# A change to a kernel

A Trainium2 kernel in Tile. Each change is traced through the code before it is run; then its result is given, and at the end why.

## The inputs

From the reference program:

~~~python
kernel_name = 'mk_xattn_ffn_d2_seqx_r8_12bbb5'
~~~

The reference program's inputs, by name, type and shape:

~~~text
x: float32 [4, 512, 128]
ctx_1024: float32 [4, 32, 128]
L0_xattn_ln_m_g: float32 [128]
L0_xattn_ln_m_b: float32 [128]
L0_xattn_ln_l_g: float32 [128]
L0_xattn_ln_l_b: float32 [128]
L0_xattn_Wq: float32 [128, 1024]
L0_xattn_Wkv: float32 [128, 2048]
L0_xattn_Wout: float32 [1024, 128]
L0_ffn_router_w: float32 [128, 8]
L0_ffn_router_b: float32 [8]
L0_ffn_w1: float32 [8, 128, 1024]
L0_ffn_w2: float32 [8, 512, 128]
L1_xattn_w_q: float32 [128, 128]
L1_xattn_w_kv: float32 [128, 16]
L1_xattn_w_concat: float32 [128, 128]
L1_ffn_Wr: float32 [128, 8]
L1_ffn_Wg: float32 [8, 128, 256]
L1_ffn_Wu: float32 [8, 128, 256]
L1_ffn_Wd: float32 [8, 256, 128]
~~~

## The kernel

This version passes the check below. Parts that the changes do not touch are left out, as marked.

~~~python
from contextlib import ExitStack
import numpy as np
import concourse.bass as bass
import concourse.tile as tile
from concourse import mybir
from concourse._compat import with_exitstack
F32 = mybir.dt.float32
F32R = mybir.dt.float32r
I32 = mybir.dt.int32
AF = mybir.ActivationFunctionType
ALU = mybir.AluOpType
AX = mybir.AxisListType
PSUM = bass.MemoryType.PSUM
DRAM = bass.MemoryType.DRAM
B, S, D = 4, 512, 128
# ... lines 16 to 21 stand in the diff
_C = {}
# ... lines 23 to 29 stand in the diff
C_N, C_A = _n, _C["sel"].start
def const_array():
    c = np.zeros((128, C_N), np.float32)
    p = np.arange(128)
    c[:, _C["id"]] = np.eye(128)
    c[:, _C["one"]] = 1.0
    c[:, _C["u"]] = p[:, None] < p[None, :]
    c[0, _C["e0"]] = 1.0
    c[64, _C["e64"]] = 1.0
    for h in range(4):
# ... lines 40 to 48 stand in the diff
    ctx, tc, x, ctx_in, lmg, lmb, llg, llb, Wq, Wkv, Wout, rw, rb, w1, w2,
    wq1, wkv1, wcat, Wr, Wg, Wu, Wd, cst_in, out,
):
    nc = tc.nc
    E = ctx.enter_context
    ET = mybir.EngineType
    pass
    one = E(tc.tile_pool(name="one", bufs=1))
    p2 = E(tc.tile_pool(name="p2", bufs=2))
    dr = E(tc.tile_pool(name="dr", bufs=1, space=DRAM))
    psS = E(tc.tile_pool(name="psS", bufs=3, space=PSUM))
    psC = E(tc.tile_pool(name="psC", bufs=2, space=PSUM))
    psV = E(tc.tile_pool(name="psV", bufs=1, space=PSUM))
    psM = E(tc.tile_pool(name="psM", bufs=2, space=PSUM))
# ... lines 63 to 65 left out
    def fbank():
        return bank(*fill[0])
    now = [0]
    todo = {}
    def at(hs, f, *args):
        assert hs >= now[0]
        todo.setdefault(hs, []).append((lambda: f(*args)) if args else f)
    def later(k, f, *args):
        at(now[0] + k, f, *args)
    def tick():
        q = todo.get(now[0], [])
        while q:
            q.pop(0)()
        todo.pop(now[0], None)
        now[0] += 1
    def drain():
        while todo:
            tick()
    def mm(out, lhsT, rhs, start=True, stop=True):
        return nc.tensor.matmul(out, lhsT, rhs, start=start, stop=stop)
    def mm3(out, lhs, rhs, start=True, stop=True, key=None):
        ins = mm(out, lhs[0], rhs[0], start, False)
        if key:
            held(ins, key)
        mm(out, lhs[0], rhs[1], False, False)
        mm(out, lhs[1], rhs[0], False, stop)
    def sub_hi(eng, lo, full, hi):
        eng.tensor_tensor(lo, full, hi.bitcast(F32), ALU.subtract)
    def dup(dst, src):
        nc.sync.dma_start(dst.bitcast(F32), src.bitcast(F32))
    mark = {}
    def held(ins, key):
        tc.add_manual_dep(
            ins.ins, mark[key].ins.name,
            mybir.DependencyInfo(mybir.DependencyClass.Sync, mybir.DependencyReason.DATA), reason="kept off the start",
        )
    def pin(ins):
        if "exp" in mark:
# ... lines 104 to 109 stand in the diff
            t = p2.tile([128, NT, 6], F32, name="ln_st", tag="ln_st")
            mv = p2.tile([128, NT, 2], F32, name="ln_mv", tag="ln_mv")
            for i in range(n):
                nc.vector.bn_stats(t[:, i, :], src[:, i, :])
            for i in range(n):
                nc.vector.bn_aggr(mv[:, i, :], t[:, i, :])
            ve = p2.tile([128, NT], F32, name="ln_ve", tag="ln_ve")
            if twice:
# ... lines 118 to 126 stand in the diff
                ins = nc.vector.tensor_scalar(
                    dst[:, i, :], src[:, i, :], mv[:, i, 0:1], rs[:, i : i + 1],
                    ALU.subtract, ALU.mult,
                )
                if i == 0:
                    pin(ins)
        return stats, apply
    def transposed(z):
        ps = fbank()
        for i in range(NT):
            nc.tensor.transpose(ps[:, i * 128 : (i + 1) * 128], z[:, i, :], ident)
        return ps
    xs = one.tile([128, B * NT, 128], F32, name="xs")
    cst = one.tile([128, C_A], F32, name="cst")
    def load_x(b):
        ld = nc.sync.dma_start(xs[:, b * NT : (b + 1) * NT, :], x[b].rearrange("(t p) d -> p t d", p=128))
        if b:
            held(ld, "third")
    cx = one.tile([128, NT, 128], F32, name="cx", tag="rec")[:, 0:1, :]
# ... lines 146 to 153 stand in the diff
    for i, p in enumerate((llg, llb, lmg, lmb)):
        (nc.sync if i < 2 else nc.gpsimd).dma_start(gb[:, i : i + 1], p.rearrange("(p o) -> p o", o=1))
    rws = one.tile([128, NE], F32, name="rws")
    rbs = one.tile([128, NE], F32, name="rbs")
    wrs = one.tile([128, NE], F32, name="wrs")
    wo = one.tile([128, 8, 128], F32, name="wo", tag="wo")
    selm = one.tile([128, 128], F32R, name="selm")
    wp = one.tile([128, 6144], F32R, name="wp", tag="wp")
    whi = wp[:, 0:3072].rearrange("p (i c) -> p i c", i=3)
# ... lines 163 to 165 left out
    big = one.tile([128, NS * 4096], F32R, name="big")
    stk = big.rearrange("p (s k i c) -> p s k i c", s=NS, k=4, i=2)
    RA, RB, LA, LB = ([stk[:, s, k] for s in range(NS)] for k in range(4))
    Ahi = one.tile([128, B, H, CK], F32R, name="Ahi")
    Alo = one.tile([128, B, H, CK], F32R, name="Alo")
    vcz = [one.tile([128, H, DH], F32, name=f"vcz{i}") for i in range(2)]
    vcd = dr.tile([B, CK, H, DH], F32, name="vcd")
    dens = [dr.tile([4, 512], F32, name=f"den{i}") for i in range(2)]
    with tc.tile_pool(name="raw", bufs=1) as raw:
# ... lines 175 to 178 left out
        nc.sync.dma_start(cst[:, 128:], cst_in[:, 128:C_A])
        for v in vcz:
            nc.gpsimd.memset(v, 0.0)
        def split_w(i, c, eng, key=None):
            ins = nc.scalar.copy(whi[:, i, c], wraw[:, i, c])
            if key:
                held(ins, key)
            sub_hi(eng, wlo[:, i, c], wraw[:, i, c], whi[:, i, c])
        lat, V, mcx = {}, {}, {}
        def prep_batch(b):
            z = one.tile([128, NT, 128], F32, name="lnz", tag="lnz")
            n1 = layer_norm(z, xs[:, b * NT : (b + 1) * NT, :], NT, True)
# ... lines 191 to 193 left out
            def ev():
                hi = p2.tile([128, 512], F32R, name="lathi", tag="lathi")
                lo = p2.tile([128, 512], F32R, name="latlo", tag="latlo")
                ins = nc.scalar.activation(hi, st["ps"], AF.Identity, bias=gb[:, 1:2], scale=gb[:, 0:1])
                mark.setdefault("lat", ins)
                st["lf"] = one.tile([128, 512], F32, name="latf", tag="latf")
                nc.vector.tensor_scalar(st["lf"], st["ps"], gb[:, 0:1], gb[:, 1:2], ALU.mult, ALU.add)
                lat[b] = (hi, lo)
            def lo_():
                hi, lo = lat[b]
                sub_hi(nc.vector, lo, st["lf"], hi)
            return [n1[0], n1[1], tr, ev, lo_]
        def proj_q(b, pr):
            s = (b * 8 + pr) % NS
            sl = slice(pr * 128, pr * 128 + 128)
            ra, rb_ = RA[s], RB[s]
            ps = bank(psM, "m")
            mm3(ps, (Wt[0][0][:, sl], Wt[0][1][:, sl]), lat[b])
            nc.scalar.copy(ra[0:64, 0, :], ps[0:64, :])
            ins = (nc.scalar.copy if b + pr else nc.vector.tensor_copy)(ra[64:128, 1, :], ps[64:128, :])
            mark.setdefault("proj", ins)
            dup(ra[64:128, 0, :], ra[0:64, 0, :])
            dup(ra[0:64, 1, :], ra[64:128, 1, :])
            def lo():
                sub_hi(nc.vector, rb_[0:64, 0, :], ps[0:64, :], ra[0:64, 0, :])
                sub_hi(nc.vector, rb_[64:128, 1, :], ps[64:128, :], ra[64:128, 1, :])
            later(1, lo)
        def proj_k(b, pr):
# ... lines 222 to 230 left out
            def lo():
# ... lines 232 to 234 left out
        def proj_v(b, g, hh):
# ... lines 236 to 240 left out
            for i in range(2):
                ts = slice((hh * 2 + i) * 128, (hh * 2 + i) * 128 + 128)
# ... lines 243 to 257 left out
        def prep_ctx():
            cn = raw.tile([128, 1, 128], F32, name="cn")
# ... lines 260 to 330 left out
        def coarse(b, pr):
# ... lines 332 to 344 left out
            def g1():
# ... lines 346 to 348 left out
                ins = nc.scalar.copy(mT, ps[0:8, 0:128])
# ... lines 350 to 359 left out
        acc, osb, P4, half, psvs = {}, {}, {}, {}, {}
        def s_tile(b, pr, i, kt):
# ... lines 362 to 367 left out
            P = pP.tile([128, 512], F32, name="P", tag="P")
            mark["exp"] = nc.scalar.activation(P, ps, AF.Exp, scale=DH ** -0.5)
            return P
        def ctx_tile(b, g):
# ... lines 372 to 377 left out
            P = p2.tile([128, 512], F32, name="P4", tag="P4")
# ... lines 379 to 385 left out
                a = pA.tile([128, 512], F32, name="acc", tag="acc")
# ... lines 387 to 415 left out
        def den(b, g):
# ... lines 417 to 419 left out
            r = one.tile([128, 512], F32, name="rec", tag="rec")
# ... lines 421 to 439 left out
            later(9, mul, 1)
        def outproj(b, g):
            ps = fbank()
            for t in range(NT):
                for pp in range(2):
                    o = osb[(b, g * 2 + pp)]
                    mm(ps[:, t * 128 : t * 128 + 128], o[:, t * 128 : t * 128 + 128], wo[:, g * 2 + pp, :],
                       pp == 0, pp == 1)
            xt = xs[:, b * NT : (b + 1) * NT, :].rearrange("p t d -> p (t d)")
            later(1, lambda: nc.vector.tensor_tensor(xt, ps, xt, ALU.add))
        c0, c1, v0, v1 = slice(0, 128), slice(128, 1024), slice(0, 256), slice(256, 1024)
# ... lines 451 to 465 left out
        drain()
        proj_q(0, 0)
        cfs[4]()
        sraw = one.tile([128, 512], F32, name="sraw", tag="rec")[:, 0 : C_N - C_A]
        held(nc.sync.dma_start(sraw, cst_in[:, C_A:]), "lat")
        for d, a in ((wo, Wout.rearrange("(p r) d -> r p d", r=128)), (rws, rw), (rbs, rb.partition_broadcast(128)), (wrs, Wr)):
            held(nc.sync.dma_start(d, a), "lat")
        cs = {k: sraw[:, v.start - C_A : v.stop - C_A] for k, v in _C.items() if v.start >= C_A}
        def stacks(k):
            cp = nc.scalar.copy if k else nc.vector.tensor_copy
            fs = (
                cp(stk[0:64, k, 3, 1, :], bc(cs["e0"][0:64], [64, 512])),
                cp(stk[64:65, k, 3, 0, :], bc(cs["e64"][64:65], [1, 512])),
                nc.scalar.copy(stk[0:64, k, 1, 1, :], bc(cs["e64"][0:64], [64, 512])),
            )
            for f in fs:
                if k:
                    held(f, "proj")
        stacks(0)
        fs = coarse(0, 0)
        for f in fs[:-2] + ctx_max(0, 0, 4) + fs[-2:]:
            f()
        drain()
        cfs[5]()
        cfs[6]()
        c1, c2 = slice(128, 256), slice(256, 1024)
# ... lines 492 to 496 left out
        nc.vector.tensor_copy(selm, cs["sel"])
        for i in (1, 0):
            split_w(i, c2, nc.gpsimd, "proj")
        cfs[7](range(1, B))
        for k in range(1, NS):
            stacks(k)
        prep_vctx(cpar)
    pO = E(tc.tile_pool(name="pO", bufs=4))
    pP = E(tc.tile_pool(name="pP", bufs=10))
# ... lines 506 to 534 stand in the diff
                for t in range(NT):
                    mm(ps[:, t * NE : t * NE + NE], st["zT"][:, t * 128 : t * 128 + 128], self.w)
                i = self.bs.index(b) * NT
                dst = self.lg[:, i : i + NT, :]
                pl = ps[:, 0 : NT * NE].rearrange("p (t e) -> p t e", e=NE)
                if self.bias is None:
                    nc.vector.tensor_copy(dst, pl)
                else:
                    nc.vector.tensor_tensor(dst, pl, bc(self.bias[:, None, :], [128, NT, NE]), ALU.add)
            return [s, a, tr, lg]
        def top(self, src):
            n = self.n
            desc = bc(cst[:, None, _C["desc"]], [128, n, NE])
            m = sm.tile([128, n, 1], F32, name="mx", tag="mx", bufs=2)
            nc.vector.tensor_reduce(m[:, :, 0], src, AX.X, ALU.max)
            q = sm.tile([128, n, NE], F32, name="q", tag="q", bufs=2)
            nc.vector.tensor_tensor(q, src, bc(m, [128, n, NE]), ALU.is_equal)
            nc.vector.tensor_tensor(q, q, desc, ALU.mult)
            k = sm.tile([128, n, 1], F32, name="k", tag="k", bufs=2)
            nc.vector.tensor_reduce(k[:, :, 0], q, AX.X, ALU.max)
            O = sm.tile([128, n, NE], F32, name="O", tag="O", bufs=2)
            nc.vector.tensor_tensor(O, q, bc(k, [128, n, NE]), ALU.is_equal)
            return m, O
        def choose(self):
            n, lg = self.n, self.lg
            m1, O1 = self.top(lg)
            self.Os = [O1]
            if self.topk == 1:
                ex = sm.tile([128, n, NE], F32, name="ex", tag="q", bufs=2)
                nc.vector.tensor_tensor(ex, lg, bc(m1, [128, n, NE]), ALU.subtract)
                nc.scalar.activation(ex, ex, AF.Exp)
                self.ex = ex
                self.Ot = O1
            else:
                l2 = sm.tile([128, n, NE], F32, name="l2", tag="l2")
                nc.vector.scalar_tensor_tensor(l2, O1, -3.0e38, lg, ALU.mult, ALU.add)
                m2, O2 = self.top(l2)
                self.Os.append(O2)
                d = sm.tile([128, n], F32, name="dl", tag="dl")
                nc.vector.tensor_tensor(d, m2[:, :, 0], m1[:, :, 0], ALU.subtract)
                nc.scalar.activation(d, d, AF.Exp)
                self.ex = d
# ... lines 577 to 597 stand in the diff
                s = sm.tile([128, n], F32, name="ws", tag="ws")
                nc.vector.tensor_reduce(s, self.ex, AX.X, ALU.add)
                w = one.tile([128, n], F32, name=f"w{self.key}")
                nc.vector.reciprocal(w, s)
                self.wts = [w]
            else:
                s = sm.tile([128, n], F32, name="ws", tag="ws")
                nc.vector.tensor_scalar(s, self.ex, 1.0, None, ALU.add)
                wa = one.tile([128, n], F32, name=f"wa{self.key}")
                wb = one.tile([128, n], F32, name=f"wb{self.key}")
                nc.vector.reciprocal(wa, s)
                nc.vector.tensor_tensor(wb, wa, self.ex, ALU.mult)
# ... lines 610 to 663 stand in the diff
        def regs():
            _, v = nc.values_load_multi_w_load_instructions(
                r.ti[0:1, :], engines=[mybir.EngineType.PE], min_val=0, max_val=NE - 1,
                skip_runtime_bounds_check_because="the expert number is clamped to 0..7 where it is computed",
# ... lines 668 to 685 stand in the diff
            ps = bank(psM, "m")
            nc.tensor.transpose(ps[:, 0:128], xt[j // LD][:, j % LD, :], ident)
            xx = p2.tile([128, 4, 128], F32R, name="xx", tag="P4")
            xh, xl = xx[:, 0], xx[:, 1]
            nc.scalar.copy(xh, ps[:, 0:128])
            sub_hi(nc.vector, xl, ps[:, 0:128], xh)
            xT[j] = (xh, xl)
        def Hs(j):
            if j >= r.ntl:
                return
            e, xx = es[j], xT.pop(j)
            h = [bank(psS, "s") for _ in range(nch // 2)]
            for c, ps in enumerate(h):
# ... lines 699 to 701 left out
            th = pP.tile([128, 512], F32, name="th", tag="P")[:, 0:F]
            nc.scalar.activation(th, a, AF.Tanh, scale=0.5)
            nc.vector.scalar_tensor_tensor(th, th, 1.0, a, ALU.add, ALU.mult)
            nc.vector.scalar_tensor_tensor(th, th, 0.5, g, ALU.mult, ALU.mult)
            act[j] = th
        def T(j):
            if not 0 <= j < r.ntl:
# ... lines 709 to 712 left out
                nc.tensor.transpose(ps[:, c * 128 : c * 128 + 128], th[:, c * 128 : c * 128 + 128], ident)
            aTs[j] = aT = pP.tile([128, 512], F32, name="aT", tag="P")[:, 0:F]
            nc.scalar.copy(aT, ps[:, 0:F])
        def Y(j):
            if not 0 <= j < r.ntl:
                return
            aT = aTs.pop(j)
            py = bank(psV, "v")
            for c in range(nch):
# ... lines 722 to 755 stand in the diff
    m16 = bc(cst[:, _C["m16"]][:, :, None], [128, H, CK])
    def prep_l1():
# ... lines 758 to 764 stand in the diff
            nc.sync.dma_start(st["wk"], wkv1)
            nc.sync.dma_start(st["wc"], wcat)
        def b_():
            ps = fbank()
            nc.tensor.transpose(ps[:, 0:128], st["cx"], ident)
            nc.tensor.transpose(ps[:, 128:256], st["wq"], ident)
            st["cT"] = one.tile([128, 512], F32, name="cT1", tag="rec")
            nc.scalar.copy(st["cT"][:, 0:256], ps[:, 0:256])
            wt = st["cT"][:, 256:512].rearrange("p (i h c) -> p i h c", i=2, c=8)
            for i in range(2):
                nc.vector.tensor_copy(wt[:, i], bc(st["wk"][:, None, i * 8 : i * 8 + 8], [128, 16, 8]))
        def c():
            ps = fbank()
            for i in range(2):
                mm(ps[:, i * 128 : i * 128 + 128], st["cT"][:, 256 + i * 128 : 384 + i * 128], st["cT"][:, 0:128])
            kv = one.tile([128, 512], F32, name="kv1", tag="latf")[:, 0:256]
            nc.scalar.copy(kv, ps[:, 0:256])
            st["kv"] = kv.rearrange("p (a b k) -> p a b k", a=2, b=B)
        fs += [a, None, b_, None, c, None]
        def d(b, i):
            bd = pA.tile([128, H, CK], F32, name="bd", tag="acc")
            nc.vector.tensor_tensor(bd, bc(st["kv"][:, i, b, None, :], [128, H, CK]), m16, ALU.mult)
            st[("bd", i, b)] = bd
        def e(b):
            ps = fbank()
            mm(ps, st["cT"][:, 128:256], st[("bd", 0, b)].rearrange("p h k -> p (h k)"))
            nc.scalar.copy(Mh[:, b], ps)
            sub_hi(nc.vector, Ml[:, b], ps, Mh[:, b])
        def f(b):
            ps = fbank()
            bd = st[("bd", 1, b)]
            for j in range(4):
                mm(ps[:, j * 128 : j * 128 + 128], bd[:, j * 4 : j * 4 + 4, :].rearrange("p h k -> p (h k)"), st["wc"])
            nc.scalar.copy(VW[b], ps)
        for b in range(B):
            fs += [lambda b=b: d(b, 0), lambda b=b: d(b, 1), lambda b=b: e(b), lambda b=b: f(b)]
        return fs
    def attn1_prep(b):
        st = {}
        z = pA.tile([128, NT, 128], F32, name="z1", tag="acc")
        s, a = layer_norm(z, xs[:, b * NT : (b + 1) * NT, :], NT)
        def tr():
            st["ps"] = transposed(z)
            zh = p2.tile([128, 512], F32R, name="zh", tag="lathi")
            nc.scalar.copy(zh, st["ps"])
            zl = p2.tile([128, 512], F32R, name="zl", tag="latlo")
# ... lines 811 to 813 left out
    def attn1_tile(st, b, t):
        ts = slice(t * 128, t * 128 + 128)
        q = {}
        def s():
            q["s"] = fbank()
            mm3(q["s"], (st["z"][0][:, ts], st["z"][1][:, ts]), (Mh[:, b], Ml[:, b]))
        def mx():
            s3 = q["s"].rearrange("p (h k) -> p h k", k=CK)
            q["m"] = sm.tile([128, H, 1], F32, name="mx1", tag="mx1", bufs=2)
            nc.vector.tensor_reduce(q["m"][:, :, 0], s3, AX.X, ALU.max)
            q["P"] = pA.tile([128, H, CK], F32, name="P1", tag="acc")
            nc.vector.tensor_tensor(q["P"], s3, bc(q["m"], [128, H, CK]), ALU.subtract)
            nc.scalar.activation(q["P"], q["P"], AF.Exp, scale=8.0 ** -0.5)
        def su():
            d = sm.tile([128, H, 1], F32, name="sm1", tag="sm1", bufs=2)
            nc.vector.tensor_reduce(d[:, :, 0], q["P"], AX.X, ALU.add)
            rc = sm.tile([128, H, 1], F32, name="rc1", tag="rc1", bufs=2)
            nc.vector.reciprocal(rc, d)
            nc.gpsimd.tensor_tensor(q["P"], q["P"], bc(rc, [128, H, CK]), ALU.mult)
        def tr():
# ... lines 834 to 837 left out
            q["T"] = pA.tile([128, 512], F32, name="PT", tag="acc")
            nc.scalar.copy(q["T"], ps)
        def o():
# ... lines 841 to 843 left out
            xt = xs[:, b * NT + t, :]
# ... lines 845 to 869 left out
    def gu_load():
        v = [p2.tile([128, NT, 256], F32, name=f"gu{i}", tag="V").rearrange("p a c -> p (a c)") for i in range(2)]
        v.append(one.tile([128, 8, 128], F32, name="gu2", tag="wo").rearrange("p a c -> p (a c)"))
        r = [p2.tile([128, 512], F32, name=f"gu{i}", tag="R") for i in (3, 4)]
        we["g"] = [v[e // 2][:, e % 2 * 512 : e % 2 * 512 + 512] for e in range(6)] + r
        for e in range(NE):
            nc.scalar.dma_start(we["g"][e][:, 0:256], Wg[e])
            nc.scalar.dma_start(we["g"][e][:, 256:512], Wu[e])
# ... lines 878 to 880 left out
    def wcol(n, o):
        return lambda e, c: big[:, bass.ds(e * n + o + c * 512, 512)]
    def wdn(n, o):
        return lambda e, c: we["t"][:, bass.ds(e * n + o + c * 128, 128)]
# ... lines 885 to 892 left out
    drain()
    r0 = [Route(f"0{i}", bs, rws, rbs, 1) for i, bs in enumerate(GROUPS)]
    def run_at(h, fs, step=1):
        for i, f in enumerate(fs):
            if f is not None:
                at(h + i * step, f)
        return h + len(fs) * step
    def at_list(h, ks, fs):
        for k, f in zip(ks, fs):
            at(h + k, f)
    pend = []
    base = now[0]
    def slot(u):
        cur, nx, nx2, pv, pv2 = U(u), U(u + 1), U(u + 2), U(u - 1), U(u - 2)
        h0 = base + u * 16
        if pv2:
            at(h0 + 4, outproj, *pv2)
        if pv:
            at(h0 + 8, den, *pv)
        if u == 0:
            for i, pr in enumerate((1, 2, 3)):
                at(h0 + i * 3, proj_q, 0, pr)
                at(h0 + i * 3 + 1, proj_k, 0, pr)
                for k, f in enumerate(coarse(0, pr)):
                    at(h0 + 3 + k // 4 if i == 0 else h0 + 3 + i * 4 + k // 2, f)
            at(h0 + 5, proj_v, 0, 1, 0)
            at(h0 + 14, proj_v, 0, 1, 1)
        elif nx:
            b, g = nx
            at(h0 + 0, proj_q, b, g * 2 + 1)
            at(h0 + 1, proj_k, b, g * 2 + 1)
            for h, f in zip((0, 1, 2, 2, 3, 3, 4, 5, 5, 6), coarse(b, g * 2)):
                at(h0 + h, f)
            for h, f in zip((6, 7, 8, 9, 9, 10, 11, 12, 12, 13), coarse(b, g * 2 + 1)):
                at(h0 + h, f)
            at(h0 + 3, proj_v, b, g, 0)
            at(h0 + 14, proj_v, b, g, 1)
            if g == 0:
                at(h0 + 6, load_vcz, b)
        if nx2:
            b, g = nx2
            if g == 3 and b + 1 < B:
                at(h0 + 8, load_x, b + 1)
            if g == 0:
                for h, f in zip((0, 5, 6, 7, 8), prep_batch(b)):
                    at(h0 + h, f)
                for h, f in zip((11, 13, 14, 15), ctx_max(b)):
# ... lines 940 to 962 stand in the diff
            at(h0, space)
            for e in range(6):
                at(h0 + e, w1_load, e)
            for e in range(4):
                at(h0 + 3 + e * 3, w1_split, e, nc.vector)
            at(h0 + 6, w1_load, 6)
            at(h0 + 9, w1_load, 7)
            at(h0 + 12, w2_load, 0)
            at(h0 + 14, w2_load, 2)
        b, g = units[u]
        for n in range(8):
# ... lines 974 to 978 left out
            pend.append((b, pr, kt, Ps))
            tick()
            if len(pend) > 1:
                av(*pend.pop(0))
            tick()
    while pend:
        av(*pend.pop(0))
    fill[0] = (psC, "c")
    mark.pop("exp")
    h = now[0]
    at(h, den, *units[15])
    at(h + 3, outproj, *units[14])
    at(h + 11, outproj, *units[15])
    for e in range(4, 8):
        w1_split(e, nc.vector)
        if e % 2:
# ... lines 995 to 1007 stand in the diff
                for k, f in attn1_tile(st, b, t):
# ... lines 1009 to 1053 stand in the diff
    "L0_ffn_w2", "L1_xattn_w_q", "L1_xattn_w_kv", "L1_xattn_w_concat", "L1_ffn_Wr", "L1_ffn_Wg",
    "L1_ffn_Wu", "L1_ffn_Wd",
]
def kernel(**inputs):
    import concourse.bacc as _bacc
    from concourse.bass_utils import run_bass_kernel_spmd as _run
    nc = _bacc.Bacc("TRN2", target_bir_lowering=False, num_devices=1)
    arrays, args = {}, []
    for name in _INS:
        a = np.ascontiguousarray(inputs[name])
        arrays[f"in_{name}_dram"] = a
        args.append(nc.dram_tensor(f"in_{name}_dram", a.shape, mybir.dt.from_np(a.dtype), kind="ExternalInput").ap())
    c = const_array()
    arrays["in_const_dram"] = c
    args.append(nc.dram_tensor("in_const_dram", c.shape, F32, kind="ExternalInput").ap())
    args.append(nc.dram_tensor("out_0_dram", (B, S, D), F32, kind="ExternalOutput").ap())
# ... lines 1070 to 1073 left out
~~~

## The check

Each version is built for the chip and then run in the instruction-level simulator with its race detector on. The run must end, and the outputs must be finite and agree with the reference within bounds. A version can fail by a data race, a semaphore race, a deadlock, NaN or inf, wrong values, a read of memory that it has not written, or a refusal by the build. The simulator fills memory that was never written with NaN and refuses most reads of bytes that still belong to an earlier tile. Tile gives a tile its slot at its first write; tiles of one tag take their slots in the order in which the code first writes them, while other ready work may be reordered; a deadlock over slots is found when the kernel is built.

## Change 1, to the kernel above

~~~diff
--- before.py
+++ after.py
@@ -16,6 +16,7 @@
 H, DH = 16, 64
 CK = 32
 NT = S // 128
+AHEAD = 6
 NE = 8
 EPS = 1e-5
 GROUPS = ((0, 1), (2, 3))
@@ -23,7 +24,7 @@
 _n = 0
 for _k, _w in (
     ("id", 128), ("one", 128), ("u", 128),
-    ("m16", 16), ("desc", 8), ("tri", 64), ("s128", 20), ("j", 48), ("sel", 128), ("e0", 1), ("e64", 1),
+    ("m16", 16), ("desc", 8), ("tri", 64), ("s128", 20), ("j", 128), ("tok", 24), ("slot", 40), ("sel", 128), ("e0", 1), ("e64", 1),
 ):
     _C[_k] = slice(_n, _n + _w)
     _n += _w
@@ -40,9 +41,11 @@
         c[64 + h, _C["sel"].start + h * CK : _C["sel"].start + (h + 1) * CK] = 1.0
     c[:, _C["m16"]] = (p[:, None] // 8) == np.arange(16)[None]
     c[:, _C["desc"]] = NE - np.arange(NE)
-    c[:, _C["tri"]] = (np.arange(NE)[None, :] <= np.arange(NE)[:, None]).reshape(1, 64)
+    c[:, _C["tri"]] = 128 * (np.arange(NE)[None, :] < np.arange(NE)[:, None]).reshape(1, 64)
     c[:, _C["s128"]] = 128 * np.arange(20)
-    c[:, _C["j"]] = np.arange(48)
+    c[:, _C["j"]] = np.arange(128)
+    c[:, _C["tok"]] = p[:, None] + 128 * np.arange(24) + 1
+    c[:, _C["slot"]] = p[:, None] + 128 * np.arange(40) + 1
     return c
 @with_exitstack
 def tile_block(
@@ -104,6 +107,16 @@
             held(ins, "exp")
     def bc(ap, shape):
         return ap.to_broadcast(shape)
+    def rsqrt(v, n):
+        y = p2.tile([128, NT], F32, name="ln_rs", tag="ln_rs")[:, :n]
+        t = p2.tile([128, NT], F32, name="ln_t", tag="ln_t")[:, :n]
+        nc.vector.tensor_copy(t, v.bitcast(I32))
+        nc.vector.tensor_scalar(y.bitcast(I32), t, -0.5, 1597463007.0, ALU.mult, ALU.add)
+        for _ in range(4):
+            nc.vector.scalar_tensor_tensor(t, y, -0.5, y, ALU.mult, ALU.mult)
+            nc.vector.tensor_tensor(t, t, v, ALU.mult)
+            nc.vector.scalar_tensor_tensor(y, t, 1.5, y, ALU.add, ALU.mult)
+        return y
     def layer_norm(dst, src, n, twice=False):
         st = {}
         def stats():
@@ -118,9 +131,7 @@
                 nc.vector.tensor_scalar(ve[:, :n], mv[:, :n, 1], 1.0 + EPS, EPS * EPS, ALU.mult, ALU.add)
             else:
                 nc.vector.tensor_scalar(ve[:, :n], mv[:, :n, 1], EPS, None, ALU.add)
-            rs = p2.tile([128, NT], F32, name="ln_rs", tag="ln_rs")
-            nc.gpsimd.tensor_tensor(rs[:, :n], ve[:, :n], nhalf[:, :n], ALU.pow)
-            st["mv"], st["rs"] = mv, rs
+            st["mv"], st["rs"] = mv, rsqrt(ve[:, :n], n)
         def apply():
             mv, rs = st["mv"], st["rs"]
             for i in range(n):
@@ -146,8 +157,6 @@
     load_x(0)
     nc.scalar.dma_start(cx[:, 0, :], ctx_in.rearrange("b k d -> (b k) d"))
     nc.sync.dma_start(cst[:, 0:128], cst_in[:, 0:128])
-    nhalf = one.tile([128, 4], F32, name="nhalf")
-    nc.gpsimd.memset(nhalf, -0.5)
     ident, ones = cst[:, _C["id"]], cst[:, _C["one"]]
     ones32 = ones[:, 0:32]
     gb = one.tile([128, 4], F32, name="gb")
@@ -506,29 +515,28 @@
     pA = E(tc.tile_pool(name="pA", bufs=6))
     sm = E(tc.tile_pool(name="sm", bufs=1))
     bufs, scat = {}, {}
-    def mkbuf(key, ntl):
-        xd = dr.tile([ntl * 128, 128], F32, name=f"xd{key}")
-        yd = dr.tile([ntl * 128, 128], F32, name=f"yd{key}")
-        zero = one.tile([128, 512], F32, name="zero", tag="rec")[:, 0:128]
-        held(nc.gpsimd.memset(zero, 0.0), "coarse")
-        nc.sync.dma_start(xd.rearrange("(j p) d -> p j d", p=128), bc(zero[:, None, :], [128, ntl, 128]))
-        bufs[key], scat[key] = (xd, yd), []
+    bufs, scat = {}, {}
     class Route:
         def __init__(self, key, bs, w, bias, topk):
             self.key, self.bs, self.w, self.bias, self.topk = key, bs, w, bias, topk
             self.n = len(bs) * NT
             self.ntl = self.n * topk + NE - 1
-            self.z = {}
-            self.ready = False
+            self.N = self.n * 128
+            bufs[key] = (
+                dr.tile([self.N, 128], F32, name=f"zd{key}"),
+                dr.tile([topk * self.N + self.ntl * 128, 128], F32, name=f"yd{key}"),
+            )
+            scat[key] = []
             self.lg = sm.tile([128, self.n, NE], F32, name=f"lg{key}", tag="lg", bufs=2)
         def logits(self, b):
-            z = sm.tile([128, NT, 128], F32, name="zr", tag="zr", bufs=2)
-            self.z[b] = z
+            z = one.tile([128, NT, 128], F32, name="zr", tag="lnz")
             s, a = layer_norm(z, xs[:, b * NT : (b + 1) * NT, :], NT)
             st = {}
             def tr():
+                i = self.bs.index(b) * 512
+                nc.sync.dma_start(bufs[self.key][0][i : i + 512, :].rearrange("(t p) d -> p t d", p=128), z)
                 ps = transposed(z)
-                st["zT"] = pP.tile([128, 512], F32, name="zT", tag="P")
+                st["zT"] = pA.tile([128, 512], F32, name="zT", tag="acc")
                 nc.scalar.copy(st["zT"], ps)
             def lg():
                 ps = fbank()
@@ -577,21 +585,15 @@
                 self.Ot = sm.tile([128, n, NE], F32, name="Ot", tag="Ot")
                 nc.vector.tensor_tensor(self.Ot, O1, O2, ALU.add)
         def counts(self):
-            n, cur, k = self.n, self.Ot, 1
-            while k < n:
-                nxt = sm.tile([128, n, NE], F32, name="C", tag="C", bufs=2)
-                nc.vector.tensor_copy(nxt[:, 0:k, :], cur[:, 0:k, :])
-                nc.vector.tensor_tensor(nxt[:, k:n, :], cur[:, k:n, :], cur[:, 0 : n - k, :], ALU.add)
-                cur, k = nxt, k * 2
-            ex = sm.tile([128, n, NE], F32, name="Cx", tag="Cx")
-            nc.vector.tensor_tensor(ex, cur, self.Ot, ALU.subtract)
-            ps = fbank()
-            fl = lambda a: a.rearrange("p t e -> p (t e)")
-            mm(ps[:, 0 : n * NE], cst[:, _C["u"]], fl(self.Ot), True, False)
-            mm(ps[:, 0 : n * NE], ones, fl(ex), False, True)
-            mm(ps[:, n * NE : n * NE + NE], ones, cur[:, n - 1, :])
-            self.ps = sm.tile([128, (n + 1) * NE], F32, name="cn", tag="cn")
-            nc.scalar.copy(self.ps, ps[:, 0 : (n + 1) * NE])
+            n = self.n
+            self.ps = ps = fbank()
+            O = self.Ot.rearrange("p t e -> p (t e)")
+            N = n * NE
+            mm(ps[:, 0:N], cst[:, _C["u"]], O, True, False)
+            for k in range(1, n):
+                mm(ps[:, k * NE : N], ones, O[:, 0 : N - k * NE], False, k == n - 1)
+            for k in range(n):
+                mm(ps[:, N : N + NE], ones, O[:, k * NE : k * NE + NE], k == 0, k == n - 1)
         def weights(self):
             n = self.n
             if self.topk == 1:
@@ -610,54 +612,75 @@
                 self.wts = [wa, wb]
         def places(self):
             n, ntl, ps = self.n, self.ntl, self.ps
-            cnt = sm.tile([128, NE, 1], F32, name="cnt", tag="cnt")
-            nc.vector.tensor_copy(cnt[:, :, 0], ps[:, n * NE : n * NE + NE])
             g = sm.tile([128, NE, n], F32, name="g", tag="l2")
             s128 = cst[:, None, _C["s128"]][:, :, 0:n]
+            cnt = ps[:, n * NE : n * NE + NE][:, :, None]
             nc.vector.tensor_tensor(g, bc(cnt, [128, NE, n]), bc(s128, [128, NE, n]), ALU.is_gt)
             nt = sm.tile([128, 1, NE], F32, name="nt", tag="nt")
             nc.vector.tensor_reduce(nt[:, 0, :], g, AX.X, ALU.add)
             g2 = sm.tile([128, NE, NE], F32, name="g2", tag="g2")
             tri = cst[:, _C["tri"]].rearrange("p (a b) -> p a b", b=NE)
             nc.vector.tensor_tensor(g2, bc(nt, [128, NE, NE]), tri, ALU.mult)
-            end = sm.tile([128, 1, NE], F32, name="end", tag="end")
-            nc.vector.tensor_reduce(end[:, 0, :], g2, AX.X, ALU.add)
             base = sm.tile([128, 1, NE], F32, name="base", tag="base")
-            nc.vector.tensor_tensor(base, end, nt, ALU.subtract)
-            nc.vector.tensor_scalar(base, base, 128.0, None, ALU.mult)
+            nc.vector.tensor_reduce(base[:, 0, :], g2, AX.X, ALU.add)
             rk = sm.tile([128, n, NE], F32, name="rk", tag="Cx")
             pr = ps[:, 0 : n * NE].rearrange("p (t e) -> p t e", e=NE)
             nc.vector.tensor_tensor(rk, pr, bc(base, [128, n, NE]), ALU.add)
             self.pos = []
-            for i, O in enumerate(self.Os):
+            for O in self.Os:
                 w = sm.tile([128, n, NE], F32, name="pw", tag="q", bufs=2)
                 nc.vector.tensor_tensor(w, rk, O, ALU.mult)
-                pf = sm.tile([128, n], F32, name="pf", tag="pf")
-                nc.vector.tensor_reduce(pf, w, AX.X, ALU.add)
-                pi = one.tile([128, n], I32, name=f"pos{self.key}{i}")
-                nc.vector.tensor_copy(pi, pf)
-                self.pos.append(pi)
-            te = pP.tile([128, 512], F32, name="te", tag="P")[0:1, 0 : ntl * NE].rearrange("p (j e) -> p j e", e=NE)
-            jj = cst[0:1, _C["j"]][:, 0:ntl, None]
-            nc.vector.tensor_tensor(te, bc(end[0:1], [1, ntl, NE]), bc(jj, [1, ntl, NE]), ALU.is_le)
+                pf = sm.tile([128, n, 1], F32, name="pf", tag="pf", bufs=2)
+                nc.vector.tensor_reduce(pf[:, :, 0], w, AX.X, ALU.add)
+                hi = sm.tile([128, n, 1], F32, name="hi", tag="hi", bufs=2)
+                nc.vector.tensor_scalar(hi, pf, 1.0 / 128, -0.498046875, ALU.mult, ALU.add)
+                nc.vector.tensor_scalar(hi, hi, 12582912.0, -12582912.0, ALU.add, ALU.add)
+                nc.vector.scalar_tensor_tensor(pf, hi, -128.0, pf, ALU.mult, ALU.add)
+                self.pos.append((hi, pf))
+            end = sm.tile([128, 1, NE], F32, name="end", tag="end")
+            nc.vector.scalar_tensor_tensor(end, nt, 128.0, base, ALU.mult, ALU.add)
+            te = pA.tile([128, 512], F32, name="te", tag="acc")[0:1, 0 : ntl * NE].rearrange("p (j e) -> p j e", e=NE)
+            jj = cst[0:1, _C["slot"]][:, 0:ntl, None]
+            nc.vector.tensor_tensor(te, bc(end[0:1], [1, ntl, NE]), bc(jj, [1, ntl, NE]), ALU.is_lt)
             tf = sm.tile([1, ntl], F32, name="tf", tag="tf")
             nc.vector.tensor_reduce(tf, te, AX.X, ALU.add)
             self.ti = one.tile([1, ntl], I32, name=f"ti{self.key}")
             nc.vector.tensor_scalar(self.ti, tf, float(NE - 1), None, ALU.min)
-        def scatter(self, t):
-            key = self.key
-            for pi in self.pos:
-                ins = nc.gpsimd.indirect_dma_start(
-                    out=bufs[key][0], out_offset=bass.IndirectOffsetOnAxis(ap=pi[:, t : t + 1], axis=0),
-                    in_=self.z[self.bs[t // NT]][:, t % NT, :], in_offset=None,
-                ).ins
-                tc.declare_no_dep(ins, group=key, reason="no two scatters of a group write the same row")
-                tc.add_to_no_dep_group(key, ins)
-                scat[key].append(ins)
-            if t == self.n - 1:
-                self.ready = True
+        def invert(self):
+            n, ntl, N = self.n, self.ntl, self.N
+            st = {}
+            def chunk(k, c):
+                hi, lo = self.pos[k]
+                ts = slice(c * NT, c * NT + NT)
+                if k + c == 0:
+                    st["ps"] = fbank()
+                T = sm.tile([128, NT, ntl], F32, name="T", tag="T", bufs=2)
+                nc.vector.tensor_tensor(T, bc(hi[:, ts], [128, NT, ntl]), bc(cst[:, None, _C["j"]][:, :, 0:ntl], [128, NT, ntl]), ALU.is_equal)
+                tok = cst[:, _C["tok"]][:, k * n + c * NT : k * n + c * NT + NT, None]
+                nc.vector.tensor_tensor(T, T, bc(tok, [128, NT, ntl]), ALU.mult)
+                Q = sm.tile([128, NT, 128], F32, name="Q", tag="Q")
+                nc.vector.tensor_tensor(Q, bc(lo[:, ts], [128, NT, 128]), bc(cst[:, None, _C["j"]], [128, NT, 128]), ALU.is_equal)
+                for t in range(NT):
+                    mm(st["ps"][:, 0:ntl], Q[:, t, :], T[:, t, :], k + c + t == 0,
+                       k == self.topk - 1 and c * NT + t == n - 1)
+            def ids():
+                v = sm.tile([128, ntl], F32, name="v", tag="iv")
+                nc.vector.tensor_copy(v, st["ps"][:, 0:ntl])
+                m = sm.tile([128, ntl], F32, name="m", tag="im")
+                nc.vector.tensor_scalar(m, v, 0.0, None, ALU.is_equal)
+                nc.vector.scalar_tensor_tensor(m, cst[:, _C["slot"]][:, 0:ntl], float(self.topk * N), m, ALU.add, ALU.mult)
+                nc.vector.scalar_tensor_tensor(m, v, -1.0, m, ALU.add, ALU.add)
+                self.dst = one.tile([128, ntl], I32, name=f"dst{self.key}")
+                nc.vector.tensor_copy(self.dst, m)
+                if self.topk == 2:
+                    nc.vector.tensor_scalar(m, v, float(N), float(-N), ALU.is_gt, ALU.mult)
+                    nc.vector.tensor_tensor(v, v, m, ALU.add)
+                nc.vector.tensor_scalar(v, v, -1.0, 0.0, ALU.add, ALU.max)
+                self.src = one.tile([128, ntl], I32, name=f"src{self.key}")
+                nc.vector.tensor_copy(self.src, v)
+            return [lambda k=k, c=c: chunk(k, c) for k in range(self.topk) for c in range(len(self.bs))] + [ids]
     def ffn(r, wh, wl, wd, nch):
-        xd, yd = bufs[r.key]
+        zd, yd = bufs[r.key]
         LD = 4
         F = nch * 128
         es, xt, xT, act, aTs = [], {}, {}, {}, {}
@@ -668,18 +691,13 @@
             )
             es.extend(v)
         def load(j):
-            if j < r.ntl and j % LD == 0:
-                m = min(LD, r.ntl - j)
-                xt[j // LD] = t = pP.tile([128, LD, 128], F32, name="xt", tag="P")
-                ld = nc.sync.dma_start(
-                    t[:, 0:m, :], xd[j * 128 : (j + m) * 128, :].rearrange("(j p) d -> p j d", p=128)
-                ).ins
-                for ins in scat[r.key]:
-                    tc.add_manual_dep(
-                        ld, ins.name,
-                        mybir.DependencyInfo(mybir.DependencyClass.Sync, mybir.DependencyReason.DATA),
-                        reason="a tile's rows may come from any of the scatters",
-                    )
+            if j < r.ntl:
+                if j % LD == 0:
+                    xt[j // LD] = pP.tile([128, LD, 128], F32, name="xt", tag="P")
+                nc.gpsimd.indirect_dma_start(
+                    out=xt[j // LD][:, j % LD, :], out_offset=None, in_=zd,
+                    in_offset=bass.IndirectOffsetOnAxis(ap=r.src[:, j : j + 1], axis=0),
+                )
         def X(j):
             if j >= r.ntl:
                 return
@@ -722,34 +740,46 @@
                 mm(py[:, 0:128], aT[:, c * 128 : c * 128 + 128], wd(es[j], c), c == 0, c == nch - 1)
             y = pO.tile([128, 512], F32, name="y", tag="osb")[:, 0:128]
             nc.scalar.copy(y, py[:, 0:128])
-            nc.sync.dma_start(yd[j * 128 : j * 128 + 128, :], y)
+            ins = nc.gpsimd.indirect_dma_start(
+                out=yd, out_offset=bass.IndirectOffsetOnAxis(ap=r.dst[:, j : j + 1], axis=0), in_=y, in_offset=None,
+            ).ins
+            tc.declare_no_dep(ins, group=r.key, reason="every slot has a row of its own")
+            tc.add_to_no_dep_group(r.key, ins)
+            scat[r.key].append(ins)
         def step(j):
             if j == 0:
-                load(0)
-                load(4)
+                for i in range(AHEAD):
+                    load(i)
                 regs()
                 X(0)
                 X(1)
-            load(j + 8)
+            load(j + AHEAD)
             Hs(j)
             T(j - 1)
             X(j + 2)
             Y(j - 2)
         return [lambda j=j: step(j) for j in range(r.ntl + 2)]
-    ygs = {}
-    def combine(r, b, t):
-        i = r.bs.index(b) * NT + t
-        xt = xs[:, b * NT + t, :]
-        for k, (pi, w) in enumerate(zip(r.pos, r.wts)):
-            if t == 0:
-                ygs[k] = pA.tile([128, NT, 128], F32, name="yg", tag="acc")
-            yg = ygs[k][:, t, :]
-            nc.gpsimd.indirect_dma_start(
-                out=yg, out_offset=None, in_=bufs[r.key][1],
-                in_offset=bass.IndirectOffsetOnAxis(ap=pi[:, i : i + 1], axis=0),
-            )
-            later(3, lambda yg=yg, w=w: nc.vector.scalar_tensor_tensor(
-                xt, yg, w[:, i : i + 1], xt, ALU.mult, ALU.add))
+    def combine(r, b):
+        i = r.bs.index(b) * NT
+        yg = []
+        def load():
+            for k in range(r.topk):
+                yg.append(pA.tile([128, NT, 128], F32, name="yg", tag="acc"))
+                ld = nc.sync.dma_start(
+                    yg[k], bufs[r.key][1][k * r.N + i * 128 : k * r.N + i * 128 + 512, :].rearrange("(t p) d -> p t d", p=128)
+                ).ins
+                for ins in scat[r.key]:
+                    tc.add_manual_dep(
+                        ld, ins.name,
+                        mybir.DependencyInfo(mybir.DependencyClass.Sync, mybir.DependencyReason.DATA),
+                        reason="a token's rows may come from any of the scatters",
+                    )
+        def add():
+            for t in range(NT):
+                xt = xs[:, b * NT + t, :]
+                for y, w in zip(yg, r.wts):
+                    nc.vector.scalar_tensor_tensor(xt, y[:, t, :], w[:, i + t : i + t + 1], xt, ALU.mult, ALU.add)
+        return [load, add]
     Mh = Ahi.rearrange("p b h k -> p b (h k)")
     Ml = Alo.rearrange("p b h k -> p b (h k)")
     VW = [vcz[b // 2][:, (b % 2) * 8 : (b % 2) * 8 + 8, :].rearrange("p a c -> p (a c)") for b in range(B)]
@@ -758,7 +788,7 @@
         st = {}
         fs = []
         def a():
-            t = one.tile([128, NT, 128], F32, name="l1in", tag="lnz")
+            t = one.tile([128, 8, 128], F32, name="l1in", tag="wo")
             st["cx"], st["wq"], st["wc"], st["wk"] = t[:, 0], t[:, 1], t[:, 2], t[:, 3, 0:16]
             nc.sync.dma_start(st["cx"], ctx_in.rearrange("b k d -> (b k) d"))
             nc.sync.dma_start(st["wq"], wq1)
@@ -940,23 +970,17 @@
                     at(h0 + h, f)
             at(h0 + 10, proj_q, b, g * 2)
             at(h0 + 12, proj_k, b, g * 2)
-    def route_tail(r, h, gap):
-        h = run_at(h, [r.choose, r.counts, r.weights, None, r.places, None], 1)
-        for t in range(r.n):
-            at(h + t * gap, r.scatter, t)
-        return h + r.n * gap
+    def route_tail(r, h, gap=1):
+        return run_at(h, [r.choose, r.counts, r.weights, None, r.places] + r.invert(), gap)
     for u in range(len(units)):
         slot(u)
         h0 = base + u * 16
-        if 1 <= u <= 4:
-            i = (u - 1) // 2
-            at(h0 + 13, mkbuf, f"{(u - 1) % 2}{i}", (1 + (u - 1) % 2) * len(GROUPS[i]) * NT + NE - 1)
         if u == 8:
             at_list(h0, (0, 5, 6, 8), r0[0].logits(0))
         if u == 11:
             at_list(h0, (0, 5, 6, 8), r0[0].logits(1))
         if u == 12:
-            route_tail(r0[0], h0 + 2, 4)
+            route_tail(r0[0], h0 + 2, 2)
         if u == 14:
             at_list(h0 + 8, (0, 5, 6, 8), r0[1].logits(2))
         if u == 15:
@@ -995,13 +1019,11 @@
             w2_load(e - 1)
     at(h + 14, wd_load)
     at(h + 30, gu_load)
-    def start(fs, h):
-        return run_at(h, [f for f in fs], 1)
-    def second(i, h):
+    def second(i):
+        h = now[0]
         r = Route(f"1{i}", GROUPS[i], wrs, None, 2)
         for b in r.bs:
-            for t in range(NT):
-                at(h + t, combine, r0[i], b, t)
+            run_at(h, combine(r0[i], b), 3)
             st, fs = attn1_prep(b)
             run_at(h + 7, fs)
             for t in range(NT):
@@ -1009,45 +1031,35 @@
                     at(h + 11 + t * 2 + k, f)
             run_at(h + 24, r.logits(b))
             h += 9
-        return r, h + 20
-    def run(steps, k):
+        route_tail(r, h + 20, 1)
+        drain()
+        return r
+    def run(steps):
         for f in steps:
             f()
-            for _ in range(k):
-                tick()
-    h = run_at(now[0] + 14, r0[1].logits(3))
-    hr = route_tail(r0[1], h, 1)
-    run_at(now[0] + 1, prep_l1())
+            tick()
+        drain()
+    def finish(r):
+        for b in r.bs:
+            run_at(now[0], combine(r, b) + [lambda b=b: nc.sync.dma_start(
+                out[b].rearrange("(t p) d -> p t d", p=128), xs[:, b * NT : (b + 1) * NT, :])], 3)
+        drain()
     W0 = (wcol(2048, 0), wcol(2048, 1024), wdn(512, 0), 4)
     W1 = (wcol(1024, 0), wcol(1024, 512), wdn(256, 4096), 2)
-    run(ffn(r0[0], *W0), 2)
-    assert hr <= now[0], (hr, now)
-    ra, h = second(0, now[0])
-    hr = route_tail(ra, h, 1)
-    run(ffn(r0[1], *W0), 2)
+    drain()
+    route_tail(r0[1], run_at(now[0], r0[1].logits(3)))
+    run_at(now[0] + 1, prep_l1())
+    drain()
+    run(ffn(r0[0], *W0))
+    ra = second(0)
+    run(ffn(r0[1], *W0))
     for e in range(NE):
         gu_split(e)
-    rb_, h = second(1, now[0])
-    while now[0] < hr:
-        tick()
-    hr = route_tail(rb_, h, 1)
-    run(ffn(ra, *W1), 1)
-    while now[0] < hr:
-        tick()
-    def finish(r, b, h):
-        for t in range(NT):
-            at(h + t, combine, r, b, t)
-        at(h + NT + 3, lambda: nc.sync.dma_start(
-            out[b].rearrange("(t p) d -> p t d", p=128), xs[:, b * NT : (b + 1) * NT, :]))
-        return h + NT
-    h = now[0]
-    for b in GROUPS[0]:
-        h = finish(ra, b, h)
-    run(ffn(rb_, *W1), 1)
-    h = now[0]
-    for b in GROUPS[1]:
-        h = finish(rb_, b, h)
-    drain()
+    rb_ = second(1)
+    run(ffn(ra, *W1))
+    finish(ra)
+    run(ffn(rb_, *W1))
+    finish(rb_)
 _INS = [
     "x", "ctx_1024", "L0_xattn_ln_m_g", "L0_xattn_ln_m_b", "L0_xattn_ln_l_g", "L0_xattn_ln_l_b",
     "L0_xattn_Wq", "L0_xattn_Wkv", "L0_xattn_Wout", "L0_ffn_router_w", "L0_ffn_router_b", "L0_ffn_w1",
~~~

### Trace

1. The diff in order.
- Constants: `AHEAD = 6`; `j` goes to 128, with new `tok` 24 and `slot` 40; `tri` becomes a strict mask times 128.
- `rsqrt`: tags `ln_rs` and `ln_t` in `p2`; the gpsimd pow and `nhalf` go.
- `mkbuf` and `xd` go; `Route` makes `zd` and `yd` in DRAM. `zr` moves to `one` tag `lnz`, `zT` to `pA` tag `acc`.
- `counts`: prefix sum by matmuls, kept in PSUM. `places`: hi/lo split, `te` in tag `acc`. `scatter` becomes `invert`.
- `ffn`: gathers from `zd`, scatters into `yd`. `combine`: plain loads.
- `prep_l1`: `l1in` moves from tag `lnz` to tag `wo`, as [128, 8, 128].
- Tail: `drain()` calls between phases, and a new order of route, `prep_l1`, ffn and `second`.

2. Constants. Widths before `sel` are 3*128+16+8+64+20+128+24+40 = 684, so C_A = 684 and C_N = 814. `sraw` takes 130 of 512 columns. Largest uses: `tok` index 8+4+4 = 16 of 24, `slot` 23 of 40. All fit.

3. `rsqrt`. 1597463007 is the usual seed. Each of four rounds forms -0.5*y*y*v, then (t+1.5)*y, which is Newton's step. The integer is rounded in fp32 (the Trainium skill's VectorE page says compute is fp32, exact below 2^24); that disturbs only low seed bits, and four rounds absorb it. `y` keeps the tag and depth of the old `rs`.

4. `counts`, n = 8, N = 64. The first matmul writes columns 0:64 with start. k = 1 adds O[0:56] at 8:64; k = 4 adds O[0:32] at 32:64; k = 7 adds O[0:8] at 56:64. Tile t thus receives all earlier tiles once. Does the later start at column 64 destroy the prefix? The Trainium skill's PSUM page says `first_mm` clears bits over the bank, not data, and no addition to 0:64 follows. Harmless. In `places`, `g` and `rk` each take one PSUM input, which is legal on VectorE.

5. hi/lo. For position 128q+r, the value q + r/128 - 0.498046875 lies between q-0.498 and q+0.494, so adding and removing 12582912 gives q, and lo = r. `end` is compared with 128j+1 by is_lt, the same as end <= 128j for integers. Correct.

6. `invert` and `ids`. Each slot receives k*N + token + 1. An empty slot has v = 0 and m = topk*N + slot + 1, so dst = topk*N + slot, inside `yd`. For topk 2, v > N takes off N; v = N stays in the first half. src is clamped at 0. Every token row of `yd` is written once, so `combine` reads no unwritten row. Its loads name each scatter by a Sync dependency, and `scat` is complete because `run` ends before `combine` is traced.

7. Gathers. `load(0)` to `load(5)` create xt[0] and xt[1]; step 2 creates xt[2] at j = 8; for ntl = 15 the last tile holds 12, 13 and 14. X reads only loaded columns. `pP` has ten slots, and an xt tile is finished by X(4m+3) at step 4m+1. No knot there.

8. Tag `lnz` now holds `lnz` and `zr`. `zr` is written in `a` and last read by `tr`. prep_batch runs at u = 2, 6, 10 and the logits at u = 8, 11, 14 and the tail. Each tile is released by work that needs no later `lnz` tile. This closes.

9. Tag `wo` in `one`, bufs=1. Users are `wo`, then `gu2` and `l1in`. Which of the last two is first in code order? The tail has `at(h + 30, gu_load)`, then the definitions, then a new bare `drain()`, and only after it `run_at(now[0] + 1, prep_l1())`. `drain` ticks until `todo` is empty, so it executes `gu_load`, whose `nc.scalar.dma_start(we["g"][e][:, 0:256], Wg[e])` for e = 4 and 5 writes `gu2`. `l1in` is first written by `prep_l1`'s `a`, later. So `gu2` takes the slot left by `wo`, and `l1in` must wait until `gu2` is released.

10. When is `gu2` released? Its contents are the layer 1 gate and up weights, consumed by `gu_split(e)`, called in the tail only after `run(ffn(r0[1], *W0))`. Its body is left out, but `wcol(1024, ...)` in W1 reads `big`, so the split weights must land in `big`. W0's `wcol(2048, ...)` reads `big` too, at a register-held column, for both layer 0 ffns. The overwrite in `gu_split` therefore follows the matmuls of `ffn(r0[1])`.

11. Does `ffn(r0[1])` need anything of `prep_l1`? Not by data: it needs r0[1]'s `ti`, `src` and `dst`. By slots it does. With T the tick after the drain, logits(3) runs at T..T+3, `choose` T+4, `counts` T+5, `weights` T+6, `places` T+8. `prep_l1` runs `a` at T+1, `b_` T+3, `c` T+5, and the first `d` at T+7.

12. First link: `d` at T+7 first writes `bd` in `pA` tag `acc`, and `places` at T+8 first writes `te` in the same tag. Tiles of one tag are first written in code order, so `te` follows `bd`. `bd` reads `st["kv"]`, which comes from `cT`, which comes from `l1in`. `ti` is computed from `te`, and `regs()` reads `ti` before any expert matmul of r0[1].

13. Second link, independent of the first: `b_` at T+3 takes a `psC` bank by transposing `st["cx"]`, a slice of `l1in`. `counts` at T+5 takes a later bank of tag `c`. Its first write must follow that of `b_`, so the counts of r0[1] wait on `l1in` as well.

14. Can reordering of ready work escape? The circle is: `l1in` write, release of `gu2`, `gu_split`, `big` free of `ffn(r0[1])`, `ti` of r0[1], `te` and `counts`, `bd` and `b_`, `l1in` write. Every edge is a data dependency, a slot release or the order within one tag. More slots in `acc` or `psC` would not help, because what holds them up is the order of first writes. In the earlier code `l1in` sat in `lnz` and had no tie to `gu2`.

15. Weighing. The arithmetic, indices, DRAM ordering and operand rules traced above hold. The slot circle through tag `wo` does not depend on timing, and is met while the build allocates slots, before any simulated value. The one unseen part is the body of `gu_split`, and its role is fixed by its callers. The forecast is a deadlock over slots, found at the build.

Verdict before the run: it deadlocks (chance of passing: 4 in 100).

### Result

The version deadlocked.

~~~text
DeadlockException: Deadlock detected!
Tile l1in_5436 (needed by I-5437, InstDMACopy from kernel.py::793) is waiting for a slot of tag 'wo' of pool 'one' (bufs=1); all of that tag's slots are held by gu2_5384.
If the tiles on a line above must be live at the same time, raise bufs= for their tag or give some of them another tag.
  line 1082, in kernel: with tile.TileContext(nc) as tc:
~~~

## Trying a fix

Steps 9 and 14 found it: `l1in_5436`, needed by I-5437, is step 9's `l1in`, and `gu2_5384` holds the single slot of tag `wo` (bufs=1). The repair must make `prep_l1` write before `gu_load`; the tag change can stay.

~~~diff
--- before.py
+++ after.py
@@ -1019,5 +1019,4 @@
             w2_load(e - 1)
     at(h + 14, wd_load)
-    at(h + 30, gu_load)
     def second(i):
         h = now[0]
@@ -1051,4 +1050,5 @@
     run_at(now[0] + 1, prep_l1())
     drain()
+    gu_load()
     run(ffn(r0[0], *W0))
     ra = second(0)
~~~

Tag `wo` now passes from `wo` to `l1in`, then to `gu2`. The last `f(b)` releases `l1in` without needing any expert weights, and `gu_load` still precedes every `gu_split`. The new order delays the other weight loads in tags `V` and `R`, for which no printed tail line competes. What remains is a second fault hidden by this build stop, in the new gathers, scatters or `acc` slots; a pass is likelier than not. Chance of passing: 77 in 100.

The patched version passed the check.

The pass confirms that `l1in` before `gu2` in tag `wo` breaks the circle; the patched version was not run on a chip. The patch cures the fault and keeps the new tag, but gives up issuing layer 1's gate and up loads before `prep_l1`. "The repair must make `prep_l1` write before `gu_load`" is too strong: another tag for `l1in`, such as its earlier `lnz`, is another place to mend, untested here.

## Why change 1 failed

The deciding rule is stated with the check: tiles of one tag are first written in the order in which the code writes them. With one slot, no use of the earlier tile may therefore depend on the later tile. Before the change `l1in` had tag `lnz`, so the place of `gu_load` in the code did not matter to it.

On a chip. The build stops while the instructions are being ordered, so no program exists and nothing reaches a chip.

The trace in hindsight. Step 9 decided the case and holds: the bare `drain()` executes `gu_load` first, and the message names that holder and that waiter.

Step 10 rested on the left-out body of `gu_split`, inferred from `wcol(1024, ...)`. Steps 12 and 13 give paths through `acc` and `psC` that the message does not spell out, and step 14 joins them with step 10 into the circle. Step 15 is too narrow in calling the body of `gu_split` the one unseen part: `bank`, on which step 13 rests, is left out too. The patched version passes after changing only the place of `gu_load`, which bears out the circle as a whole, though not each of its links. It keeps the arithmetic and DRAM ordering of steps 3 to 7, which therefore pass the check on its inputs.

To carry over. When a tile moves to another tag, or the calls that first write a tag's tiles change their order, list that tag's users in the order in which deferred calls and drains really execute them. Then check whether a later tile can only get its slot from earlier ones that have a use depending on that later tile, also through first-write order in other tags.
